# Expert 0's weight transposes moved up beside the norms that follow the second attention, and the down-projection matmuls respread over the slots of each expert chunk

A Trainium2 kernel in raw Bass, reviewed for correctness before it was run.

## The reference

~~~python
import numpy as np
import jax
import jax.numpy as jnp
def _softmax(x, axis=-1):
    return jax.nn.softmax(x, axis=axis)
def _gelu(x):
    return jax.nn.gelu(x, approximate=True)
def _silu(x):
    return jax.nn.silu(x)
def _sigmoid(x):
    return jax.nn.sigmoid(x)
def _layernorm(x, axis=-1, eps=1e-05):
    m = jnp.mean(x, axis=axis, keepdims=True)
    v = jnp.var(x, axis=axis, keepdims=True)
    return (x - m) / jnp.sqrt(v + eps)
def _scatter_add(tgt, idx, src, axis=0):
    return tgt.at[idx].add(src)
def _segment_sum(src, seg, n):
    return jax.ops.segment_sum(src, seg, n)
kernel_name = 'mk_flamingo_gated_d2_seqx_r8_3b3645'
def setup_inputs(seed: int=0):
    np.random.seed(seed)
    _w = jnp.asarray
    def _rec_inputs():
        import jax
        import jax.numpy as jnp
        _rk = jax.random.key(seed)
        x = 0.0002279 + 0.9999 * jax.random.normal(jax.random.fold_in(_rk, 1), (16, 100, 128), jnp.float32)
        _lenS = 100 - jax.random.randint(jax.random.fold_in(_rk, 7), (16,), 0, max(1, 100 // 4) + 1, jnp.int32)
        _lenS2 = 1444 - jax.random.randint(jax.random.fold_in(_rk, 8), (16,), 0, max(1, 1444 // 4) + 1, jnp.int32)
        _ctx_1024P = jax.random.normal(jax.random.fold_in(_rk, 11), (16, 16, 128), jnp.float32)
        _ctx_1024c = jax.random.dirichlet(jax.random.fold_in(_rk, 511), 0.3 * jnp.ones((16,), jnp.float32), (16, 1444))
        _ctx_1024t = jnp.einsum('bsk,bkd->bsd', _ctx_1024c, _ctx_1024P)
        _ctx_1024t = _ctx_1024t * jax.lax.rsqrt(jnp.mean(jnp.square(_ctx_1024t)) + 1e-12) * 0.953939
        ctx_1024 = -0.000125008 + 0.999885 * (_ctx_1024t + 0.3 * jax.random.normal(jax.random.fold_in(_rk, 611), (16, 1444, 128), jnp.float32))
        _g = jax.random.normal(jax.random.fold_in(_rk, 9001), (2, 2), jnp.float32)
        _g = jnp.sign(_g) * jnp.maximum(jnp.abs(_g), 1.0) + (_g == 0) * 1.0
        g_xattn = _g[0]
        g_ffn = _g[1]
        return (x, ctx_1024, g_xattn, g_ffn)
    x, ctx_1024, g_xattn, g_ffn = _rec_inputs()
    def _L0_xattn_setup():
        import jax, jax.numpy as jnp
        import numpy as np
        DIM = 128
        HEADS = 8
        DIM_HEAD = 64
        INNER = HEADS * DIM_HEAD
        EPS = 1e-05
        def layernorm(x, w, b):
            mu = jnp.mean(x, axis=-1, keepdims=True)
            var = jnp.var(x, axis=-1, keepdims=True)
            return (x - mu) * jax.lax.rsqrt(var + EPS) * w + b
        key = jax.random.key(seed)
        ks = jax.random.split(key, 7)
        b, n_media, n_lat = (16, 256, 64)
        x = jax.random.normal(ks[0], (b, n_media, DIM), dtype=jnp.float32)
        latents = jax.random.normal(ks[1], (b, n_lat, DIM), dtype=jnp.float32)
        ln_m_w = jnp.ones((DIM,), jnp.float32)
        ln_m_b = jnp.zeros((DIM,), jnp.float32)
        ln_l_w = jnp.ones((DIM,), jnp.float32)
        ln_l_b = jnp.zeros((DIM,), jnp.float32)
        Wq = jax.random.normal(ks[2], (DIM, INNER), dtype=jnp.float32) * DIM ** (-0.5)
        Wkv = jax.random.normal(ks[3], (DIM, 2 * INNER), dtype=jnp.float32) * DIM ** (-0.5)
        Wout = jax.random.normal(ks[4], (INNER, DIM), dtype=jnp.float32) * INNER ** (-0.5)
        return {'x': x, 'latents': latents, 'ln_m_w': ln_m_w, 'ln_m_b': ln_m_b, 'ln_l_w': ln_l_w, 'ln_l_b': ln_l_b, 'Wq': Wq, 'Wkv': Wkv, 'Wout': Wout}
    _L0_xattn_all = _L0_xattn_setup()
    _L0_xattn_in = {k: v for k, v in _L0_xattn_all.items() if k in ('ln_m_w', 'ln_m_b', 'ln_l_w', 'ln_l_b', 'Wq', 'Wkv', 'Wout')}
    del _L0_xattn_all
    def _L0_ffn_setup():
        import jax, jax.numpy as jnp
        import numpy as np
        D_MODEL = 128
        key = jax.random.key(seed)
        k_x, k_w, k_a1, k_a2 = jax.random.split(key, 4)
        x = jax.random.normal(k_x, (4, 256, D_MODEL), dtype=jnp.float32)
        weight = jax.random.normal(k_w, (D_MODEL, D_MODEL), dtype=jnp.float32) * 0.02
        aux_weight1 = jax.random.normal(k_a1, (D_MODEL, D_MODEL), dtype=jnp.float32) * 0.02
        aux_weight2 = jax.random.normal(k_a2, (D_MODEL, D_MODEL), dtype=jnp.float32) * 0.02
        bias = jnp.zeros((D_MODEL,), dtype=jnp.float32)
        return {'x': x, 'weight': weight, 'aux_weight1': aux_weight1, 'aux_weight2': aux_weight2, 'bias': bias}
    _L0_ffn_all = _L0_ffn_setup()
    _L0_ffn_in = {k: v for k, v in _L0_ffn_all.items() if k in ('weight', 'aux_weight1', 'aux_weight2', 'bias')}
    del _L0_ffn_all
    def _L1_xattn_setup():
        import jax, jax.numpy as jnp
        import numpy as np
        B, NQ, NK = (4, 256, 256)
        QDIM = CDIM = 128
        H, DH = (16, 64)
        SCALE = DH ** (-0.5)
        WSTD = 0.02
        key = jax.random.key(seed)
        ks = jax.random.split(key, 6)
        inner = H * DH
        return {'x': jax.random.normal(ks[0], (B, NQ, QDIM), dtype=jnp.float32), 'context': jax.random.normal(ks[1], (B, NK, CDIM), dtype=jnp.float32), 'Wq': jax.random.normal(ks[2], (inner, QDIM), dtype=jnp.float32) * WSTD, 'Wk': jax.random.normal(ks[3], (inner, CDIM), dtype=jnp.float32) * WSTD, 'Wv': jax.random.normal(ks[4], (inner, CDIM), dtype=jnp.float32) * WSTD, 'Wo': jax.random.normal(ks[5], (QDIM, inner), dtype=jnp.float32) * WSTD, 'bo': jnp.zeros((QDIM,), dtype=jnp.float32)}
    _L1_xattn_all = _L1_xattn_setup()
    _L1_xattn_in = {k: v for k, v in _L1_xattn_all.items() if k in ('Wq', 'Wk', 'Wv', 'Wo', 'bo')}
    del _L1_xattn_all
    def _L1_ffn_setup():
        import jax, jax.numpy as jnp
        import numpy as np
        EPS = float(jnp.finfo(jnp.float32).eps)
        TOP_K = 2
        def rmsnorm(x, w):
            return x * jax.lax.rsqrt(jnp.mean(x * x, axis=-1, keepdims=True) + EPS) * w
        B, T, D_IN, D_MODEL, D_FF, D_OUT, E = (8, 128, 128, 128, 512, 128, 8)
        STD = 0.02
        key = jax.random.key(seed)
        ks = jax.random.split(key, 8)
        return {'s': jax.random.normal(ks[0], (B, T, D_IN), dtype=jnp.float32), 'W_in': STD * jax.random.normal(ks[1], (D_MODEL, D_IN), dtype=jnp.float32), 'in_norm_w': jnp.ones((D_MODEL,), dtype=jnp.float32), 'Wr': STD * jax.random.normal(ks[2], (E, D_MODEL), dtype=jnp.float32), 'expert_bias': jnp.zeros((E,), dtype=jnp.float32), 'Wg': STD * jax.random.normal(ks[3], (E, D_FF, D_MODEL), dtype=jnp.float32), 'Wu': STD * jax.random.normal(ks[4], (E, D_FF, D_MODEL), dtype=jnp.float32), 'Wd': STD * jax.random.normal(ks[5], (E, D_MODEL, D_FF), dtype=jnp.float32), 'enorm_w': jnp.ones((E, D_MODEL), dtype=jnp.float32), 'out_norm_w': jnp.ones((D_MODEL,), dtype=jnp.float32), 'W_out': STD * jax.random.normal(ks[6], (D_OUT, D_MODEL), dtype=jnp.float32)}
    _L1_ffn_all = _L1_ffn_setup()
    _L1_ffn_in = {k: v for k, v in _L1_ffn_all.items() if k in ('W_in', 'in_norm_w', 'Wr', 'expert_bias', 'Wg', 'Wu', 'Wd', 'enorm_w', 'out_norm_w', 'W_out')}
    del _L1_ffn_all
    return {'x': x, 'ctx_1024': ctx_1024, 'g_xattn': g_xattn, 'g_ffn': g_ffn, 'L0_xattn_ln_m_w': _L0_xattn_in['ln_m_w'], 'L0_xattn_ln_m_b': _L0_xattn_in['ln_m_b'], 'L0_xattn_ln_l_w': _L0_xattn_in['ln_l_w'], 'L0_xattn_ln_l_b': _L0_xattn_in['ln_l_b'], 'L0_xattn_Wq': _L0_xattn_in['Wq'], 'L0_xattn_Wkv': _L0_xattn_in['Wkv'], 'L0_xattn_Wout': _L0_xattn_in['Wout'], 'L0_ffn_weight': _L0_ffn_in['weight'], 'L0_ffn_aux_weight1': _L0_ffn_in['aux_weight1'], 'L0_ffn_aux_weight2': _L0_ffn_in['aux_weight2'], 'L0_ffn_bias': _L0_ffn_in['bias'], 'L1_xattn_Wq': _L1_xattn_in['Wq'], 'L1_xattn_Wk': _L1_xattn_in['Wk'], 'L1_xattn_Wv': _L1_xattn_in['Wv'], 'L1_xattn_Wo': _L1_xattn_in['Wo'], 'L1_xattn_bo': _L1_xattn_in['bo'], 'L1_ffn_W_in': _L1_ffn_in['W_in'], 'L1_ffn_in_norm_w': _L1_ffn_in['in_norm_w'], 'L1_ffn_Wr': _L1_ffn_in['Wr'], 'L1_ffn_expert_bias': _L1_ffn_in['expert_bias'], 'L1_ffn_Wg': _L1_ffn_in['Wg'], 'L1_ffn_Wu': _L1_ffn_in['Wu'], 'L1_ffn_Wd': _L1_ffn_in['Wd'], 'L1_ffn_enorm_w': _L1_ffn_in['enorm_w'], 'L1_ffn_out_norm_w': _L1_ffn_in['out_norm_w'], 'L1_ffn_W_out': _L1_ffn_in['W_out']}
def reference(x, ctx_1024, g_xattn, g_ffn, L0_xattn_ln_m_w, L0_xattn_ln_m_b, L0_xattn_ln_l_w, L0_xattn_ln_l_b, L0_xattn_Wq, L0_xattn_Wkv, L0_xattn_Wout, L0_ffn_weight, L0_ffn_aux_weight1, L0_ffn_aux_weight2, L0_ffn_bias, L1_xattn_Wq, L1_xattn_Wk, L1_xattn_Wv, L1_xattn_Wo, L1_xattn_bo, L1_ffn_W_in, L1_ffn_in_norm_w, L1_ffn_Wr, L1_ffn_expert_bias, L1_ffn_Wg, L1_ffn_Wu, L1_ffn_Wd, L1_ffn_enorm_w, L1_ffn_out_norm_w, L1_ffn_W_out):
    import jax
    import jax.numpy as jnp
    def _L0_xattn_ref(x, latents, ln_m_w, ln_m_b, ln_l_w, ln_l_b, Wq, Wkv, Wout):
        import jax, jax.numpy as jnp
        import numpy as np
        DIM = 128
        HEADS = 8
        DIM_HEAD = 64
        INNER = HEADS * DIM_HEAD
        EPS = 1e-05
        def layernorm(x, w, b):
            mu = jnp.mean(x, axis=-1, keepdims=True)
            var = jnp.var(x, axis=-1, keepdims=True)
            return (x - mu) * jax.lax.rsqrt(var + EPS) * w + b
        scale = DIM_HEAD ** (-0.5)
        xn = layernorm(x, ln_m_w, ln_m_b)
        ln = layernorm(latents, ln_l_w, ln_l_b)
        b = xn.shape[0]
        q = ln @ Wq
        kv_input = jnp.concatenate([xn, ln], axis=-2)
        kv = kv_input @ Wkv
        k, v = jnp.split(kv, 2, axis=-1)
        def to_heads(t):
            return t.reshape(b, t.shape[1], HEADS, DIM_HEAD).transpose(0, 2, 1, 3)
        q, k, v = (to_heads(q) * scale, to_heads(k), to_heads(v))
        sim = jnp.einsum('bhid,bhjd->bhij', q, k)
        attn = jax.nn.softmax(sim, axis=-1)
        out = jnp.einsum('bhij,bhjd->bhid', attn, v)
        out = out.transpose(0, 2, 1, 3).reshape(b, out.shape[2], INNER)
        return out @ Wout
    def _L0_ffn_ref(x, weight, aux_weight1, aux_weight2, bias):
        import jax, jax.numpy as jnp
        import numpy as np
        D_MODEL = 128
        h = jnp.einsum('btc,cd->btd', x, weight)
        h = jnp.einsum('btc,cd->btd', h, aux_weight1)
        h = jnp.einsum('btc,cd->btd', h, aux_weight2)
        return jnp.tanh(h + bias)
    def _L1_xattn_ref(x, context, Wq, Wk, Wv, Wo, bo):
        import jax, jax.numpy as jnp
        import numpy as np
        B, NQ, NK = (4, 256, 256)
        QDIM = CDIM = 128
        H, DH = (16, 64)
        SCALE = DH ** (-0.5)
        WSTD = 0.02
        b, nq, _ = x.shape
        nk = context.shape[1]
        q = (x @ Wq.T).reshape(b, nq, H, DH)
        k = (context @ Wk.T).reshape(b, nk, H, DH)
        v = (context @ Wv.T).reshape(b, nk, H, DH)
        sim = jnp.einsum('bihd,bjhd->bhij', q, k) * SCALE
        attn = jax.nn.softmax(sim, axis=-1)
        out = jnp.einsum('bhij,bjhd->bihd', attn, v).reshape(b, nq, H * DH)
        return out @ Wo.T + bo
    def _L1_ffn_ref(s, W_in, in_norm_w, Wr, expert_bias, Wg, Wu, Wd, enorm_w, out_norm_w, W_out):
        import jax, jax.numpy as jnp
        import numpy as np
        EPS = float(jnp.finfo(jnp.float32).eps)
        TOP_K = 2
        def rmsnorm(x, w):
            return x * jax.lax.rsqrt(jnp.mean(x * x, axis=-1, keepdims=True) + EPS) * w
        B, T, _ = s.shape
        x = s.reshape(B * T, -1)
        h = rmsnorm(x @ W_in.T, in_norm_w)
        logits = h @ Wr.T
        _, idx = jax.lax.top_k(logits + expert_bias, TOP_K)
        sel = jnp.take_along_axis(logits, idx, axis=-1)
        g_topk = jax.nn.softmax(sel, axis=-1)
        N = logits.shape[0]
        gates = jnp.zeros_like(logits).at[jnp.arange(N)[:, None], idx].set(g_topk)
        out = jnp.zeros_like(h)
        for e in range(Wg.shape[0]):
            gate = jax.nn.silu(h @ Wg[e].T)
            up = h @ Wu[e].T
            oe = rmsnorm(gate * up @ Wd[e].T, enorm_w[e])
            out = out + gates[:, e:e + 1] * oe
        s_hat = rmsnorm(out, out_norm_w) @ W_out.T
        return s_hat.reshape(B, T, -1)
    x = x + jnp.tanh(g_xattn[0]) * _L0_xattn_ref(ctx_1024, _layernorm(x, axis=-1), L0_xattn_ln_m_w, L0_xattn_ln_m_b, L0_xattn_ln_l_w, L0_xattn_ln_l_b, L0_xattn_Wq, L0_xattn_Wkv, L0_xattn_Wout)
    x = x + jnp.tanh(g_ffn[0]) * _L0_ffn_ref(_layernorm(x, axis=-1), L0_ffn_weight, L0_ffn_aux_weight1, L0_ffn_aux_weight2, L0_ffn_bias)
    x = x + jnp.tanh(g_xattn[1]) * _L1_xattn_ref(_layernorm(x, axis=-1), ctx_1024, L1_xattn_Wq, L1_xattn_Wk, L1_xattn_Wv, L1_xattn_Wo, L1_xattn_bo)
    x = x + jnp.tanh(g_ffn[1]) * _L1_ffn_ref(_layernorm(x, axis=-1), L1_ffn_W_in, L1_ffn_in_norm_w, L1_ffn_Wr, L1_ffn_expert_bias, L1_ffn_Wg, L1_ffn_Wu, L1_ffn_Wd, L1_ffn_enorm_w, L1_ffn_out_norm_w, L1_ffn_W_out)
    return x
_drawn_inputs = setup_inputs
def setup_inputs(seed=0):
    import zlib
    import numpy as np
    out = dict(_drawn_inputs(seed))
    spreads = {'g_ffn': (-1.0, 0.6),
     'L0_xattn_ln_m_w': (1.0, 0.2),
     'L0_xattn_ln_m_b': (0.0, 0.1),
     'L0_xattn_ln_l_w': (1.0, 0.2),
     'L0_xattn_ln_l_b': (0.0, 0.28),
     'L0_ffn_bias': (0.0, 0.1),
     'L1_xattn_bo': (0.0, 0.1),
     'L1_ffn_in_norm_w': (1.0, 0.2),
     'L1_ffn_expert_bias': (0.0, 0.1),
     'L1_ffn_enorm_w': (1.0, 0.2),
     'L1_ffn_out_norm_w': (1.0, 0.2)}
    factors = {'L0_ffn_weight': 3.673,
     'L0_ffn_aux_weight1': 3.247,
     'L0_ffn_aux_weight2': 3.595,
     'L1_xattn_Wq': 8.0,
     'L1_xattn_Wk': 7.9}
    for name, (base, spread) in spreads.items():
        noise = np.random.default_rng([zlib.crc32(name.encode()), seed]).standard_normal(out[name].shape)
        drawn = base * np.exp(spread * noise) if base else spread * noise
        out[name] = jnp.asarray(drawn.astype(out[name].dtype))
    for name, factor in factors.items():
        out[name] = (out[name] * factor).astype(out[name].dtype)
    return out
~~~

## The kernel before

This version passed the check below.

Parts that the change does not touch are left out, as marked.

~~~python
from contextlib import ExitStack
import concourse.bass as bass
from concourse import mybir
F32 = mybir.dt.float32
F16 = mybir.dt.float16
ALU = mybir.AluOpType
ACT = mybir.ActivationFunctionType
AX = mybir.AxisListType
P = 128
B, NQ, C = 16, 100, 128
NK = 1444
KT = (NK + P - 1) // P
KLAST = NK - (KT - 1) * P
CH = NK // 4
DH = 64
LN_EPS = 1e-5
RMS_EPS = 1.1920928955078125e-07
E, FF = 8, 512
FT = FF // P
WSCALE = 256.0
GROUP = 4
class Layer:
# ... lines 23 to 53 left out
LOOPS = B // 2
# ... lines 55 to 61 left out
def flamingo_kernel(nc, a):
    ctx = ExitStack()
    with ctx:
        def sb(name, shape, dt=F32):
            return ctx.enter_context(nc.sbuf_tensor(name, shape, dt))
        def sem(name):
            return ctx.enter_context(nc.semaphore(name))
# ... lines 69 to 75 left out
        KW = (KT + 1) * P
        XThi = sb("XThi", [P, 2, KW], F16)
        XTlo = sb("XTlo", [P, 2, KW], F16)
        QW = L1.T * P
# ... lines 80 to 85 left out
        ZT = sb("ZT", [P, 2, QW])
# ... lines 87 to 126 left out
        LATC = slice(KT * P, KT * P + NQ)
        wraw = sb("wraw", [P, 48, C])
        wT = sb("wT", [P, 20, C])
        score = ctx.enter_context(nc.psum_tensor("score", [P, 4, 512], F32))
        turn = ctx.enter_context(nc.psum_tensor("turn", [P, 2, 512], F32))
        vbank = ctx.enter_context(nc.psum_tensor("vbank", [P, 512], F32))
        side = ctx.enter_context(nc.psum_tensor("side", [P, 512], F32))
        S = {n: sem(n) for n in """waited down_copied null_ready score_copied var_ready rstd_ready ms_ready coef_ready acc_ready act_ready ahi_ready alo_ready coef_step ctx_in0 ctx_in1 down_ready dve_chain
# ... lines 135 to 169 left out
        PREPARED = B + 1
# ... lines 171 to 174 left out
        GLUE = B // GROUP
        CHUNKS, UNITS = 8, 8 * FT
        NORM_PARAMS, PARAMS = 6, 6
        FIRST_WEIGHTS, WEIGHTS = 3, 10
# ... lines 179 to 197 left out
        FOLD = fold_groups()
        FOLDS = len(FOLD)
        FIRST_FOLDS = 3 + 2 * L0.heads // GROUP
# ... lines 201 to 204 left out
        def _(sp):
# ... lines 206 to 216 left out
            for at, n, src in ((0, 4, a["L0_xattn_Wq"].rearrange("c (k e) -> c k e", e=P)),
                               (4, 8, a["L0_xattn_Wkv"].rearrange("c (k e) -> c k e", e=P)),
                               (12, 4, a["L0_xattn_Wout"].rearrange("(k e) c -> e k c", e=P))):
                sp.dma_start(wraw[:, at:at + n, :], src).then_inc(S["first_weights_in"], 16)
            small_param(gin[:, 0:2], "g_xattn", "norm_params_in")
            small_param(gin[:, 2:4], "g_ffn", "norm_params_in")
# ... lines 223 to 225 left out
            for at, n, src in ((16, 8, a["L1_xattn_Wq"].rearrange("(k e) c -> e k c", e=P)),
                               (24, 8, a["L1_xattn_Wk"].rearrange("(k e) c -> e k c", e=P)),
                               (32, 8, a["L1_xattn_Wv"].rearrange("(k e) c -> e k c", e=P)),
                               (40, 8, a["L1_xattn_Wo"].rearrange("c (k e) -> c k e", e=P))):
                sp.dma_start(wraw[:, at:at + n, :], src).then_inc(S["weights_in"], 16)
            for s, w in enumerate(("L0_ffn_weight", "L0_ffn_aux_weight1", "L0_ffn_aux_weight2",
                                   "L1_ffn_W_in", "L1_ffn_W_out")):
# ... lines 233 to 240 left out
            for L in (L0, L1):
# ... lines 242 to 257 left out
                if L.lat:
                    sp.wait_ge(S["values_done"], prepared(L, LOOPS - 1, 1))
                    sp.wait_ge(S["piece_done"], every.at(L, LOOPS - 1, operands_complete(L, 1)))
                    load(c[1], 1)
            def load_expert(ep, e):
                for at, src in ((0, a["L1_ffn_Wg"][bass.ds(e, 1)].rearrange("a (k p) d -> p (a k) d", p=P)),
                                (4, a["L1_ffn_Wu"][bass.ds(e, 1)].rearrange("a (k p) d -> p (a k) d", p=P)),
                                (8, a["L1_ffn_Wd"][bass.ds(e, 1)].rearrange("a o (k p) -> o (a k) p", p=P))):
                    at += ep * 3 * FT
                    sp.dma_start(wraw[:, at:at + FT, :], src).then_inc(S[f"moe_in{ep}"], 16)
            sp.wait_ge(S["fold_done"], FOLDS)
            load_expert(0, 0)
            load_expert(1, 1)
            with sp.Fori(0, E // 2 - 1) as i:
                for ep in range(2):
                    sp.wait_ge(S["w_lo"], i * 6 + 3 * (ep + 1))
                    sp.sem_inc(S["waited"], 1)
                    load_expert(ep, 2 * i + 2 + ep)
            sp.wait_ge(S["w_lo"], 3 * (E - 1))
            load_expert(0, 0)
            sp.wait_ge(S["moe_in0"], 48 * (E // 2 + 1))
# ... lines 279 to 282 left out
        def _(pool):
            pool.sem_inc(S["alo_ready"], 1)
            nc.gpsimd.memset(raw[:, :, KT - 1, :], 0.0).then_inc(S["pad_ready"], 1)
            nc.gpsimd.memset(ident[:, :], 0.0).then_inc(S["ident_ready"], 1)
            pool.wait_ge(S["ident_ready"], 1)
            nc.gpsimd.affine_select(out=ident[:, :], in_=ident[:, :], compare_op=ALU.not_equal, fill=1.0, base=0,
# ... lines 289 to 302 left out
            def prepare(L, i, ahead, bq):
                par = ahead % 2
                X = raw[:, par, :, :]
                done = prepared(L, i, ahead)
                if L.lat:
# ... lines 308 to 316 left out
                    nc.gpsimd.tensor_tensor(X, X, lnmw[:, :].unsqueeze(1).to_broadcast([P, KT, C]),
                                            ALU.mult).then_inc(S["scaled"], 1)
                    pool.wait_ge(S["scaled"], prepared(L, i, ahead, 3))
                    nc.gpsimd.tensor_tensor(X, X, lnmb[:, :].unsqueeze(1).to_broadcast([P, KT, C]),
# ... lines 321 to 349 left out
            with pool.Fori(0, E // 2) as i:
                for J in range(CHUNKS + 2):
                    for f in range(FT):
                        if J < CHUNKS:
                            u = J * FT + f
                            pool.wait_ge(S["ahi_ready"], i * UNITS + u + 1)
                            nc.gpsimd.tensor_tensor(alo[:, J % 2, f, :], actf[:, u % 2, :], ahi[:, J % 2, f, :],
                                                    ALU.subtract).then_inc(S["alo_ready"], 1)
                        if J >= 2 and f == 2:
                            d = J % 2
# ... lines 360 to 364 left out
        def _(pe):
# ... lines 366 to 382 left out
            for s, m in enumerate((0, 3, 4)):
                tr(side[:, s * P:(s + 1) * P], Wsm[:, m, :], ident[:, :])
            tr(side[:, 3 * P:3 * P + E], Wsm[0:E, 5, :], ident[0:E, 0:E]).then_inc(S["small_ready"], 1)
            pe.wait_ge(S["small_done"], 1)
            mm(side[:, 0:P], Wsm[:, 1, :], WsmT[:, 0, :], start=True, stop=True).then_inc(S["small_ready"], 1)
            pe.wait_ge(S["small_done"], 2)
            mm(side[:, 0:P], Wf[:, 0, :], Wsm[:, 2, :], start=True, stop=True).then_inc(S["small_ready"], 1)
            pe.wait_ge(S["small_done"], 3)
            def glue_transposes(n):
                for k in range(GLUE):
                    pe.wait_ge(S["xq_ready"], n * GLUE + k + 1)
                    for s in range(GROUP):
                        b = k * GROUP + s
# ... lines 396 to 399 left out
            pe.wait_ge(S["null_ready"], 1)
            pe.wait_ge(S["glue_T_done"], GLUE)
            def attention(L):
                A0 = 0 if L.lat else L0.heads
# ... lines 404 to 466 left out
                def step(i, n, m):
# ... lines 468 to 482 left out
                    for kind, par, k in L.sched[n][1:]:
                        m += 1
                        if kind == "X":
                            if L.lat:
                                pe.wait_ge(S["normed"], prepared(L, i, 2 - par))
                            else:
                                pe.wait_ge(S[f"ctx_in{par}"], loaded(L, i, 2 - par))
                        piece(i, every.at(L, i, m), kind, par, k, 2 * i + (2 - par) if kind == "Q" else None)
                    if n <= L.N + 1:
                        values(i, n, cuts[1])
# ... lines 493 to 500 left out
                    for n in range(L.N):
                        m = step(i, n, m)
                for n in range(L.N, L.N + 3):
                    m = step(LOOPS - 1, n, m)
            attention(L0)
            glue_transposes(1)
            pe.wait_ge(S["glue_T_done"], 2 * GLUE)
            def token_matmul(weights):
                for k in range(GLUE):
                    for s in range(GROUP):
                        b = k * GROUP + s
                        last = mm(score[:NQ, k, s * P:(s + 1) * P], xqT[:, b * NQ:(b + 1) * NQ], weights,
                                  start=True, stop=True)
                    last.then_inc(S["token_mm"], 1)
            token_matmul(Wf[:, 1, :])
            glue_transposes(2)
            pe.wait_ge(S["glue_T_done"], 3 * GLUE)
            attention(L1)
            glue_transposes(3)
            pe.wait_ge(S["glue_T_done"], 4 * GLUE)
            token_matmul(WsmT[:, 1, :])
            glue_transposes(4)
            pe.wait_ge(S["glue_T_done"], 5 * GLUE)
            for b in range(B):
                last = mm(vbank[:NQ, b * E:(b + 1) * E], xqT[:, b * NQ:(b + 1) * NQ], WsmT[:, 3, 0:E],
                          start=True, stop=True)
            last.then_inc(S["logits_ready"], 1)
            def turn_weights(ep, k, value, arrived):
                pe.wait_ge(S[f"moe_in{ep}"], arrived)
                pe.wait_ge(S["w_lo"], value)
                for s in range(FT):
                    last = tr(side[:, s * P:(s + 1) * P], wraw[:, (ep * 3 + k) * FT + s, :], ident[:, :])
                last.then_inc(S["w_turned"], 1)
            for k in range(3):
                turn_weights(0, k, k, 48)
            pe.wait_ge(S["h_split"], 1)
            with pe.Fori(0, E // 2) as i:
                for J in range(CHUNKS + 1):
                    for f in range(FT):
                        if J < CHUNKS:
                            ep, j, u = J // 4, J % 4, J * FT + f
                            if u % (4 * FT) == 0:
                                pe.wait_ge(S["w_lo"], i * 6 + 3 * ep + 3)
                            pe.wait_ge(S["act_ready"], i * UNITS + u + 1)
                            cols = slice(j * 4 * NQ, (j + 1) * 4 * NQ)
                            for w in range(2):
                                out = score[:, (u % 2) * 2 + w, 0:4 * NQ]
                                wh, wl = (v[:, ep, w, f * P:(f + 1) * P] for v in (wThi, wTlo))
                                mm(out, wh, hThi[:, cols], start=True, stop=False)
                                mm(out, wh, hTlo[:, cols], start=False, stop=False)
                                last = mm(out, wl, hThi[:, cols], start=False, stop=True)
                            last.then_inc(S["gu_ready"], 1)
                        if J >= 1:
                            D, s = J - 1, f
                            ep = D // 4
                            if s == 0:
                                pe.wait_ge(S["alo_ready"], i * UNITS + D * FT + FT + 1)
                                pe.wait_ge(S["down_copied"], i * CHUNKS + D + 1)
                            toks = slice(s * NQ, (s + 1) * NQ)
                            out = turn[:NQ, D % 2, s * P:(s + 1) * P]
                            for g in range(FT):
                                dh, dl = (v[:, ep, 2, g * P:(g + 1) * P] for v in (wThi, wTlo))
                                ah, al = (v[:, D % 2, g, toks] for v in (ahi, alo))
                                mm(out, ah, dh, start=(g == 0), stop=False)
                                mm(out, ah, dl, start=False, stop=False)
                                last = mm(out, al, dh, start=False, stop=(g == FT - 1))
                            if s == GROUP - 1:
                                last.then_inc(S["down_ready"], 1)
                    if J < CHUNKS and J % 4 < 3:
                        ep, k = J // 4, J % 4
                        turn_weights(1 - ep, k, i * 6 + 3 * (ep + 1) + k, (i + 1 + ep) * 48)
            glue_transposes(5)
            pe.wait_ge(S["glue_T_done"], 6 * GLUE)
            token_matmul(WsmT[:, 2, :])
        @block.scalar
        def _(act):
            fn = nc.scalar.activation
            act.sem_inc(S["exp_done"], 1)
            act.sem_inc(S["z_scaled"], 1)
            act.sem_inc(S["down_copied"], 2)
            act.wait_ge(S["norm_params_in"], 16 * NORM_PARAMS)
            fn(gt[:, :], gin[:, :], ACT.Tanh).then_inc(S["gates_tanh"], 1)
            act.wait_ge(S["gates_tanh"], 1)
            for n, group in enumerate(FOLD):
                act.wait_ge(S["fold_ready"], n + 1)
                _, dst, scale, _ = group
                src = score[:, n % 4, :].rearrange("p (s c) -> p s c", c=P)
                fn(dst, src, ACT.Copy, scale=scale).then_inc(S["fold_done"], 1)
            act.wait_ge(S["small_ready"], 1)
            fn(WsmT[:, 0:3, :], side[:, 0:3 * P].rearrange("p (s c) -> p s c", c=P), ACT.Copy)
            fn(WsmT[:, 3, 0:E], side[:, 3 * P:3 * P + E], ACT.Copy).then_inc(S["small_done"], 1)
            for s in range(2):
                act.wait_ge(S["small_ready"], 2 + s)
                fn(Wf[:, s, :], side[:, 0:P], ACT.Copy).then_inc(S["small_done"], 1)
            def glue_copies(n):
                for k in range(GLUE):
                    act.wait_ge(S["glue_T_ready"], n * GLUE + k + 1)
                    fn(xqT[:, qcols(k)], score[:, k, 0:GROUP * NQ], ACT.Copy).then_inc(S["glue_T_done"], 1)
            glue_copies(0)
            act.wait_ge(S["glue_T_done"], GLUE)
            act.wait_ge(S["null_ready"], 1)
            def attention(L):
                def split_hi(kind, par, k, value):
                    act.wait_ge(S["piece_ready"], value)
                    if kind == "Q":
                        fn(QThi[:, par, qcols(k)], side[:, 0:GROUP * NQ], ACT.Copy).then_inc(S["piece_hi"], 1)
                    else:
                        cols = slice(k * GROUP * P, (k + 1) * GROUP * P)
                        fn(XThi[:, par, cols], side[:, :], ACT.Copy).then_inc(S["piece_hi"], 1)
                def values_hi(i, ahead, bq):
                    par = ahead % 2
# ... lines 612 to 615 left out
                    else:
                        act.wait_ge(S[f"ctx_in{par}"], loaded(L, i, ahead))
                    fn(Xhi[:, par, 0:KT, :], raw[:, par, :, :], ACT.Copy).then_inc(S["values_hi"], 1)
                act.wait_ge(S["zeros_ready"], 1)
                for m, (kind, par, k) in enumerate(L.prologue):
# ... lines 621 to 623 left out
                def step(i, n, m):
                    def pt_hi(groups):
                        for k in groups:
# ... lines 627 to 629 left out
                            w = min(GROUP, L.KT - k * GROUP) * P
                            fn(PThi[:, (n - 1) % 2, k * GROUP * P:k * GROUP * P + w],
                               turn[:, (n * L.groups + k) % 2, 0:w], ACT.Copy).then_inc(S["pt_hi"], 1)
                    if n <= L.N:
                        pt_hi(range(L.early))
# ... lines 635 to 638 left out
                    if n < L.N:
                        p = n % 2
                        act.wait_ge(S["negm_ready"], negm_c.at(L, i, n, 1))
                        for s, cols in enumerate((slice(0, NK), LATC)[:L.sums]):
                            last = fn(prob[:, p, cols], prob[:, p, cols], ACT.Exp, bias=negm[:, p:p + 1],
                                      accum_out=lsum[:, p, s:s + 1])
                        last.then_inc(S["exp_done"], 1)
                    if n <= L.N:
                        pt_hi(range(L.early, L.groups))
                    if n <= L.N + 1:
                        act.wait_ge(S["v_ready"], v_c.at(L, i, n, 1))
                        act.wait_ge(S["rinv_ready"], rinv_c.at(L, i, n))
                        fn(Zs[:, n % 2, :], vbank[:, 0:C], ACT.Copy, scale=rinv[:, n % 2:n % 2 + 1]).then_inc(S["z_scaled"], 1)
                    if n < L.N and n % L.T == L.values_at:
                        ahead = n // L.T + 1
                        values_hi(i, ahead, 2 * i + ahead)
                    return m
                with act.Fori(0, LOOPS) as i:
                    m = 0
                    for n in range(L.N):
                        m = step(i, n, m)
                for n in range(L.N, L.N + 3):
                    m = step(LOOPS - 1, n, m)
            attention(L0)
            glue_copies(1)
            for k in range(GLUE):
                act.wait_ge(S["ffn_biased"], k + 1)
                fn(tmp[:NQ, k * GROUP:(k + 1) * GROUP, :], tmp[:NQ, k * GROUP:(k + 1) * GROUP, :],
                   ACT.Tanh).then_inc(S["ffn_tanh"], 1)
            glue_copies(2)
            attention(L1)
            glue_copies(3)
            glue_copies(4)
            act.wait_ge(S["glue_T_done"], 5 * GLUE)
            fn(hThi[:, 0:B * NQ], xqT[:, 0:B * NQ], ACT.Copy).then_inc(S["h_hi"], 1)
            act.wait_ge(S["route_ready"], 1)
            fn(route[:NQ, 5, :], route[:NQ, 4, :], ACT.Exp).then_inc(S["route_exp"], 1)
            def weights_hi(ep, k, value):
                act.wait_ge(S["w_turned"], value)
                fn(wThi[:, ep, k, :], side[:, :], ACT.Copy, scale=WSCALE).then_inc(S["w_hi"], 1)
            for k in range(3):
                weights_hi(0, k, k + 1)
            with act.Fori(0, E // 2) as i:
                for J in range(CHUNKS + 2):
                    for f in range(FT):
                        if J < CHUNKS:
                            u = J * FT + f
                            act.wait_ge(S["gu_ready"], i * UNITS + u + 1)
                            fn(sil[:, u % 2, :], score[:, (u % 2) * 2, 0:4 * NQ], ACT.Silu,
                               scale=1.0 / WSCALE).then_inc(S["sil_ready"], 1)
                        if J >= 2 and f < 2:
                            D = J - 2
                            if f == 0:
                                act.wait_ge(S["down_ready"], i * CHUNKS + D + 3)
                                act.wait_ge(S["acc_ready"], i * CHUNKS + D + 1)
                                fn(dsb[:NQ, D % 2, :, :], turn[:NQ, D % 2, :].rearrange("p (s c) -> p s c", c=C),
                                   ACT.Copy).then_inc(S["down_copied"], 1)
                                act.wait_ge(S["down_copied"], i * CHUNKS + D + 3)
                            for s in (2 * f, 2 * f + 1):
                                last = fn(sqs[:NQ, D % 2, s, :], dsb[:NQ, D % 2, s, :], ACT.Square,
                                          scale=1.0 / WSCALE ** 2, accum_out=ssq[:NQ, D % 2, s:s + 1])
                            if f == 1:
                                last.then_inc(S["sq_ready"], 1)
                    if J < CHUNKS and J % 4 < 3:
                        ep, k = J // 4, J % 4
                        weights_hi(1 - ep, k, i * 6 + 3 * (ep + 1) + k + 1)
            glue_copies(5)
        @block.vector
        def _(dve):
# ... lines 708 to 721 left out
            mean, var = mvx[:NQ, :, 0], mvx[:NQ, :, 1]
            def norm_stats(src, before):
                for k in range(GLUE):
                    before(k)
                    for b in range(k * GROUP, (k + 1) * GROUP):
                        last = v.bn_stats(stat6[:NQ, b, :], src(b))
                link(last)
                for b in range(B):
                    last = v.bn_aggr(mvx[:NQ, b, :], stat6[:NQ, b, :])
                link(last)
            def ask_power(ins):
                ins.then_inc(S["var_ready"], 1)
                norms[0] += 1
            def apply(src, scale, weight=None):
                for k in range(GLUE):
                    for b in range(k * GROUP, (k + 1) * GROUP):
                        if weight is None:
                            last = v.tensor_scalar(xq[:NQ, b, :], src(b), mvx[:NQ, b, 0:1], scale[:, b:b + 1],
                                                   ALU.subtract, ALU.mult)
                        else:
                            last = v.scalar_tensor_tensor(out=xq[:NQ, b, :], in0=src(b), scalar=scale[:, b:b + 1],
                                                          in1=weight[:NQ, :], op0=ALU.mult, op1=ALU.mult)
                    last.then_inc(S["xq_ready"], 1)
            def layer_norm(src, before=lambda k: None):
                norm_stats(src, before)
                ask_power(v.tensor_scalar(s1, var, LN_EPS, None, ALU.add))
                dve.wait_ge(S["rstd_ready"], norms[0])
                apply(src, s2)
            def rms_norm(src, weight, before=lambda k: None):
                norm_stats(src, before)
                link(v.tensor_tensor(s3, mean, mean, ALU.mult))
                ask_power(v.scalar_tensor_tensor(out=s1, in0=var, scalar=RMS_EPS, in1=s3, op0=ALU.add, op1=ALU.add))
                dve.wait_ge(S["rstd_ready"], norms[0])
                apply(src, s2, weight)
            def row_stats(L, i, ahead, part):
                par = ahead % 2
                if part == 0:
                    dve.wait_ge(S[f"ctx_in{par}"], loaded(L, i, ahead))
                for t in range(5 * part, min(5 * part + 5, KT)):
                    last = v.bn_stats(stat6[:, t, :], raw[:, par, t, :])
                if part == 2:
                    last.then_inc(S["stat_step"], 1)
            def stats(L, i, ahead):
                done = prepared(L, i, ahead)
                dve.wait_ge(S["stat_step"], prepared(L, i, ahead, 2) - 1)
                dve.sem_inc(S["waited"], 1)
                for t in range(KT):
                    last = v.bn_aggr(mv[:, t, :], stat6[:, t, :])
                last.then_inc(S["stat_step"], 1)
                dve.wait_ge(S["stat_step"], prepared(L, i, ahead, 2))
                dve.wait_ge(S["normed"], done - 1)
                v.tensor_scalar(nmean_k[:, :], mv[:, :, 0], -1.0, None, ALU.mult)
                v.tensor_scalar(var_k[:, :], mv[:, :, 1], LN_EPS, None, ALU.add).then_inc(S["stats_ready"], 1)
            xv = x[:NQ, 1:, :]
            def latents(b):
                return x[:NQ, b + 1, :]
            dve.wait_ge(S["x_in"], 16)
            norm_stats(latents, lambda k: None)
            ask_power(v.tensor_scalar(s1, var, LN_EPS, None, ALU.add))
            for part in range(3):
                row_stats(L0, 0, 0, part)
            dve.wait_ge(S["rstd_ready"], 1)
            link(v.tensor_copy(s4, s2))
            link(v.tensor_tensor(s3, var, s4, ALU.mult))
            link(v.tensor_tensor(s3, s3, s4, ALU.mult))
            ask_power(v.tensor_scalar(s1, s3, LN_EPS, None, ALU.add))
            stats(L0, 0, 0)
            dve.wait_ge(S["rstd_ready"], 2)
            link(v.tensor_tensor(s3, s2, s4, ALU.mult))
            dve.wait_ge(S["norm_params_in"], 16 * NORM_PARAMS)
            for b in range(B):
                last = v.tensor_scalar(xq[:NQ, b, :], latents(b), mvx[:NQ, b, 0:1], s3[:, b:b + 1],
                                       ALU.subtract, ALU.mult)
            link(last)
# ... lines 796 to 815 left out
            def attention(L):
                def split_lo(kind, par, k, value):
                    dve.wait_ge(S["piece_hi"], value)
                    if kind == "Q":
                        v.tensor_tensor(QTlo[:, par, qcols(k)], side[:, 0:GROUP * NQ], QThi[:, par, qcols(k)],
                                        ALU.subtract).then_inc(S["piece_done"], 1)
                    else:
                        cols = slice(k * GROUP * P, (k + 1) * GROUP * P)
                        v.tensor_tensor(XTlo[:, par, cols], side[:, :], XThi[:, par, cols],
                                        ALU.subtract).then_inc(S["piece_done"], 1)
                for m, (kind, par, k) in enumerate(L.prologue):
                    split_lo(kind, par, k, split.prologue(L, m) + 1)
# ... lines 828 to 832 left out
                def pt_lo(i, n, k):
# ... lines 834 to 836 left out
                    v.tensor_tensor(PTlo[:, (n - 1) % 2, out], turn[:, (n * L.groups + k) % 2, 0:w],
                                    PThi[:, (n - 1) % 2, out], ALU.subtract).then_inc(S["pt_lo"], 1)
                def step(i, n, m):
                    p, q = n % 2, (n - 1) % 2
# ... lines 841 to 844 left out
                    dve.wait_ge(S["piece_ready"], every.at(L, i, m) + 1)
                    v.tensor_copy(ZT[:, par, k * P:(k + 1) * P], side[:, 0:P]).then_inc(S["piece_done"], 1)
                    if n <= L.N:
                        pt_lo(i, n, 0)
# ... lines 849 to 859 left out
                    for kind, par, k in L.sched[n][1:]:
# ... lines 861 to 863 left out
                        else:
                            dve.wait_ge(S["piece_ready"], every.at(L, i, m) + 1)
                            xb = x[:NQ, bass.ds(2 * i + k, 1), :].rearrange("p a c -> p (a c)")
                            v.tensor_tensor(xb, side[:NQ, 0:C], xb, ALU.add).then_inc(S["piece_done"], 1)
                    if n <= L.N:
                        dve.wait_ge(S["z_scaled"], z_c.at(L, i, n))
# ... lines 870 to 895 left out
            dve.wait_ge(S["values_done"], prepared(L0, LOOPS - 1, 2))
            layer_norm(latents)
            for k in range(GLUE):
                part = tmp[:NQ, k * GROUP:(k + 1) * GROUP, :]
                dve.wait_ge(S["token_mm"], k + 1)
                ps = score[:NQ, k, :].rearrange("p (s c) -> p s c", c=C)
                v.tensor_tensor(part, ps, fbias[:NQ, :].unsqueeze(1).to_broadcast([NQ, GROUP, C]),
                                ALU.add).then_inc(S["ffn_biased"], 1)
            def ffn_out(k):
                part = tmp[:NQ, k * GROUP:(k + 1) * GROUP, :]
                xk = xv[:, k * GROUP:(k + 1) * GROUP, :]
                dve.wait_ge(S["ffn_tanh"], k + 1)
                link(v.scalar_tensor_tensor(out=xk, in0=part, scalar=gt[:NQ, 2:3], in1=xk, op0=ALU.mult, op1=ALU.add))
            layer_norm(latents, ffn_out)
            dve.wait_ge(S["xq_ready"], 3 * GLUE)
            link(v.tensor_tensor(xv, xv, over(obias[:NQ, :]), ALU.add))
            attention(L1)
            dve.wait_ge(S["piece_done"], every.at(L1, LOOPS - 1, len(L1.flat + L1.tail)))
            layer_norm(latents)
            rms_norm(lambda b: score[:NQ, b // GROUP, b % GROUP * C:(b % GROUP + 1) * C], innw,
                     lambda k: dve.wait_ge(S["token_mm"], GLUE + k + 1))
            dve.wait_ge(S["h_hi"], 1)
            v.tensor_tensor(hTlo[:, 0:B * NQ], xqT[:, 0:B * NQ], hThi[:, 0:B * NQ], ALU.subtract).then_inc(S["h_split"], 1)
            R = [route[:NQ, k, :].rearrange("p (b e) -> p b e", e=E) for k in range(8)]
            st = [small[:NQ, k, :] for k in range(8)]
            def each(s):
                return s.unsqueeze(2).to_broadcast([NQ, B, E])
            io = iota8[:NQ, :].unsqueeze(1).to_broadcast([NQ, B, E])
            dve.wait_ge(S["logits_ready"], 1)
            link(v.tensor_copy(R[0], vbank[:NQ, 0:B * E].rearrange("p (b e) -> p b e", e=E)))
            link(v.tensor_tensor(R[1], R[0], ebias[:NQ, :].unsqueeze(1).to_broadcast([NQ, B, E]), ALU.add))
            for pick in (2, 3):
                link(v.reduce_max(st[0], R[1], AX.X))
                link(v.tensor_tensor(R[6], R[1], each(st[0]), ALU.is_equal))
                link(v.tensor_tensor(R[7], R[6], io, ALU.mult))
                link(v.tensor_reduce(st[1], R[7], AX.X, ALU.min))
                link(v.tensor_tensor(R[pick], io, each(st[1]), ALU.is_equal))
                link(v.scalar_tensor_tensor(out=R[1], in0=R[pick], scalar=-3.0e38, in1=R[1], op0=ALU.mult, op1=ALU.add))
            link(v.tensor_tensor(R[2], R[2], R[3], ALU.add))
            link(v.tensor_scalar(R[3], R[2], -1.0, 3.0e38, ALU.add, ALU.mult))
            link(v.tensor_tensor(R[3], R[3], R[0], ALU.add))
            link(v.reduce_max(st[0], R[3], AX.X))
            link(v.tensor_tensor(R[6], R[0], each(st[0]), ALU.subtract))
            link(v.tensor_tensor(R[6], R[6], R[2], ALU.mult))
            v.tensor_copy(R[4], R[6]).then_inc(S["route_ready"], 1)
            dve.wait_ge(S["route_exp"], 1)
            link(v.tensor_tensor(R[5], R[5], R[2], ALU.mult))
            link(v.reduce_sum(st[0], R[5], AX.X))
            link(v.reciprocal(st[1], st[0]))
            link(v.tensor_tensor(R[0], R[5], each(st[1]), ALU.mult))
            link(v.memset(tmp[:NQ, :, :], 0.0))
            def weights_lo(ep, k, value):
                dve.wait_ge(S["w_hi"], value)
                v.scalar_tensor_tensor(out=wTlo[:, ep, k, :], in0=side[:, :], scalar=WSCALE, in1=wThi[:, ep, k, :],
                                       op0=ALU.mult, op1=ALU.subtract).then_inc(S["w_lo"], 1)
            for k in range(3):
                weights_lo(0, k, k + 1)
            with dve.Fori(0, E // 2) as i:
                for J in range(CHUNKS + 3):
                    for f in range(FT):
                        if J < CHUNKS:
                            u = J * FT + f
                            dve.wait_ge(S["sil_ready"], i * UNITS + u + 1)
                            dve.wait_ge(S["alo_ready"], i * UNITS + max(u, 1))
                            v.tensor_tensor(actf[:, u % 2, :], score[:, (u % 2) * 2 + 1, 0:4 * NQ], sil[:, u % 2, :],
                                            ALU.mult).then_inc(S["act_ready"], 1)
                            dve.wait_ge(S["act_ready"], i * UNITS + u + 3)
                            if f == 0:
                                dve.wait_ge(S["down_ready"], i * CHUNKS + J + 1)
                            v.tensor_copy(ahi[:, J % 2, f, :], actf[:, u % 2, :]).then_inc(S["ahi_ready"], 1)
                        if J >= 3:
                            D, j = J - 3, (J - 3) % 4
                            e = 2 * i + D // 4
                            d = D % 2
                            base = i * (2 * CHUNKS) + 2 * D
                            if f == 0:
                                dve.wait_ge(S["coef_ready"], i * CHUNKS + D + 1)
                                gate = route[:NQ, 0, :].rearrange("p (b e) -> p b e", e=E)[:, j * 4:(j + 1) * 4, bass.ds(e, 1)]
                                v.scalar_tensor_tensor(out=coef[:NQ, d, 2, :].unsqueeze(2),
                                                       in0=coef[:NQ, d, 1, :].unsqueeze(2), scalar=1.0 / WSCALE ** 2,
                                                       in1=gate, op0=ALU.mult, op1=ALU.mult).then_inc(S["coef_step"], 1)
                                dve.wait_ge(S["coef_step"], base + 1)
                            last = v.scalar_tensor_tensor(
                                out=term[:NQ, d, f, :], in0=dsb[:NQ, d, f, :], scalar=coef[:NQ, d, 2, f:f + 1],
                                in1=enw[:NQ, bass.ds(e, 1), :].rearrange("p a c -> p (a c)"), op0=ALU.mult, op1=ALU.mult)
                            if f == 3:
                                last.then_inc(S["coef_step"], 1)
# ... lines 983 to 985 left out
                        if 2 <= J < CHUNKS + 2 and f == 1:
                            dve.wait_ge(S["sq_ready"], i * CHUNKS + J - 1)
                            v.tensor_scalar(coef[:NQ, J % 2, 0, :], ssq[:NQ, J % 2, :], 1.0 / C, RMS_EPS, ALU.mult,
                                            ALU.add).then_inc(S["ms_ready"], 1)
                    if J < CHUNKS and J % 4 < 3:
                        ep, k = J // 4, J % 4
                        weights_lo(1 - ep, k, i * 6 + 3 * (ep + 1) + k + 1)
            dve.wait_ge(S["acc_ready"], E // 2 * CHUNKS + 2)
            rms_norm(lambda b: tmp[:NQ, b, :], outnw)
            for k in range(GLUE):
                dve.wait_ge(S["token_mm"], 2 * GLUE + k + 1)
                xk = xv[:, k * GROUP:(k + 1) * GROUP, :]
                last = v.scalar_tensor_tensor(out=xk, in0=score[:NQ, k, :].rearrange("p (s c) -> p s c", c=C),
                                              scalar=gt[:NQ, 3:4], in1=xk, op0=ALU.mult, op1=ALU.add)
            last.then_inc(S["x_final"], 1)
_INS = ['x', 'ctx_1024', 'g_xattn', 'g_ffn', 'L0_xattn_ln_m_w', 'L0_xattn_ln_m_b', 'L0_xattn_ln_l_w',
# ... lines 1002 to 1005 left out
_OUTS = [((B, NQ, C), 'float32')]
def kernel(**inputs):
# ... lines 1008 to 1013 left out
    for name in _INS:
        a = _np.ascontiguousarray(inputs[name])
        arrays[f"in_{name}_dram"] = a
        args[name] = nc.dram_tensor(f"in_{name}_dram", a.shape, _mybir.dt.from_np(a.dtype), kind="ExternalInput").ap()
    for i, (shape, dtype) in enumerate(_OUTS):
        dt = _mybir.dt.from_np(_np.dtype(dtype))
        args["out"] = nc.dram_tensor(f"out_{i}_dram", shape, dt, kind="ExternalOutput").ap()
# ... lines 1021 to 1024 left out
~~~

## The change

The change takes the transposing and fp16 hi/lo splitting of expert 0's three weight matrices off the critical path in front of the expert loop. PE, ScalarE and VectorE do two of them around the layer norm after the second attention and the third around the RMS norm; for the first and the third, VectorE's part runs in the time VectorE would otherwise spend waiting for the reciprocal square root, through a new `meanwhile` hook. Inside the expert loop the four down-projection groups of a chunk are issued in slots 1, 2 and 3 instead of one per slot. This puts the gate/up matmuls of a chunk's slot 1, like those of slot 0, ahead of the wait for the split activations.

~~~diff
--- before.py
+++ after.py
@@ -515,25 +515,26 @@
             token_matmul(Wf[:, 1, :])
             glue_transposes(2)
             pe.wait_ge(S["glue_T_done"], 3 * GLUE)
             attention(L1)
+            def turn_weights(ep, k, value, arrived):
+                pe.wait_ge(S[f"moe_in{ep}"], arrived)
+                pe.wait_ge(S["w_lo"], value)
+                for s in range(FT):
+                    last = tr(side[:, s * P:(s + 1) * P], wraw[:, (ep * 3 + k) * FT + s, :], ident[:, :])
+                last.then_inc(S["w_turned"], 1)
+            turn_weights(0, 0, 0, 48)
+            turn_weights(0, 1, 1, 48)
             glue_transposes(3)
             pe.wait_ge(S["glue_T_done"], 4 * GLUE)
             token_matmul(WsmT[:, 1, :])
+            turn_weights(0, 2, 2, 48)
             glue_transposes(4)
             pe.wait_ge(S["glue_T_done"], 5 * GLUE)
             for b in range(B):
                 last = mm(vbank[:NQ, b * E:(b + 1) * E], xqT[:, b * NQ:(b + 1) * NQ], WsmT[:, 3, 0:E],
                           start=True, stop=True)
             last.then_inc(S["logits_ready"], 1)
-            def turn_weights(ep, k, value, arrived):
-                pe.wait_ge(S[f"moe_in{ep}"], arrived)
-                pe.wait_ge(S["w_lo"], value)
-                for s in range(FT):
-                    last = tr(side[:, s * P:(s + 1) * P], wraw[:, (ep * 3 + k) * FT + s, :], ident[:, :])
-                last.then_inc(S["w_turned"], 1)
-            for k in range(3):
-                turn_weights(0, k, k, 48)
             pe.wait_ge(S["h_split"], 1)
             with pe.Fori(0, E // 2) as i:
                 for J in range(CHUNKS + 1):
                     for f in range(FT):
@@ -549,10 +550,10 @@
                                 mm(out, wh, hThi[:, cols], start=True, stop=False)
                                 mm(out, wh, hTlo[:, cols], start=False, stop=False)
                                 last = mm(out, wl, hThi[:, cols], start=False, stop=True)
                             last.then_inc(S["gu_ready"], 1)
-                        if J >= 1:
-                            D, s = J - 1, f
+                        for s in ((), (0,), (1,), (2, 3))[f] if J >= 1 else ():
+                            D = J - 1
                             ep = D // 4
                             if s == 0:
                                 pe.wait_ge(S["alo_ready"], i * UNITS + D * FT + FT + 1)
                                 pe.wait_ge(S["down_copied"], i * CHUNKS + D + 1)
@@ -666,19 +667,20 @@
                 fn(tmp[:NQ, k * GROUP:(k + 1) * GROUP, :], tmp[:NQ, k * GROUP:(k + 1) * GROUP, :],
                    ACT.Tanh).then_inc(S["ffn_tanh"], 1)
             glue_copies(2)
             attention(L1)
+            def weights_hi(ep, k, value):
+                act.wait_ge(S["w_turned"], value)
+                fn(wThi[:, ep, k, :], side[:, :], ACT.Copy, scale=WSCALE).then_inc(S["w_hi"], 1)
+            weights_hi(0, 0, 1)
+            weights_hi(0, 1, 2)
             glue_copies(3)
+            weights_hi(0, 2, 3)
             glue_copies(4)
             act.wait_ge(S["glue_T_done"], 5 * GLUE)
             fn(hThi[:, 0:B * NQ], xqT[:, 0:B * NQ], ACT.Copy).then_inc(S["h_hi"], 1)
             act.wait_ge(S["route_ready"], 1)
             fn(route[:NQ, 5, :], route[:NQ, 4, :], ACT.Exp).then_inc(S["route_exp"], 1)
-            def weights_hi(ep, k, value):
-                act.wait_ge(S["w_turned"], value)
-                fn(wThi[:, ep, k, :], side[:, :], ACT.Copy, scale=WSCALE).then_inc(S["w_hi"], 1)
-            for k in range(3):
-                weights_hi(0, k, k + 1)
             with act.Fori(0, E // 2) as i:
                 for J in range(CHUNKS + 2):
                     for f in range(FT):
                         if J < CHUNKS:
@@ -741,17 +743,19 @@
                         else:
                             last = v.scalar_tensor_tensor(out=xq[:NQ, b, :], in0=src(b), scalar=scale[:, b:b + 1],
                                                           in1=weight[:NQ, :], op0=ALU.mult, op1=ALU.mult)
                     last.then_inc(S["xq_ready"], 1)
-            def layer_norm(src, before=lambda k: None):
+            def layer_norm(src, before=lambda k: None, meanwhile=lambda: None):
                 norm_stats(src, before)
                 ask_power(v.tensor_scalar(s1, var, LN_EPS, None, ALU.add))
+                meanwhile()
                 dve.wait_ge(S["rstd_ready"], norms[0])
                 apply(src, s2)
-            def rms_norm(src, weight, before=lambda k: None):
+            def rms_norm(src, weight, before=lambda k: None, meanwhile=lambda: None):
                 norm_stats(src, before)
                 link(v.tensor_tensor(s3, mean, mean, ALU.mult))
                 ask_power(v.scalar_tensor_tensor(out=s1, in0=var, scalar=RMS_EPS, in1=s3, op0=ALU.add, op1=ALU.add))
+                meanwhile()
                 dve.wait_ge(S["rstd_ready"], norms[0])
                 apply(src, s2, weight)
             def row_stats(L, i, ahead, part):
                 par = ahead % 2
@@ -910,11 +914,16 @@
             dve.wait_ge(S["xq_ready"], 3 * GLUE)
             link(v.tensor_tensor(xv, xv, over(obias[:NQ, :]), ALU.add))
             attention(L1)
             dve.wait_ge(S["piece_done"], every.at(L1, LOOPS - 1, len(L1.flat + L1.tail)))
-            layer_norm(latents)
+            def weights_lo(ep, k, value):
+                dve.wait_ge(S["w_hi"], value)
+                v.scalar_tensor_tensor(out=wTlo[:, ep, k, :], in0=side[:, :], scalar=WSCALE, in1=wThi[:, ep, k, :],
+                                       op0=ALU.mult, op1=ALU.subtract).then_inc(S["w_lo"], 1)
+            layer_norm(latents, meanwhile=lambda: weights_lo(0, 0, 1))
+            weights_lo(0, 1, 2)
             rms_norm(lambda b: score[:NQ, b // GROUP, b % GROUP * C:(b % GROUP + 1) * C], innw,
-                     lambda k: dve.wait_ge(S["token_mm"], GLUE + k + 1))
+                     lambda k: dve.wait_ge(S["token_mm"], GLUE + k + 1), meanwhile=lambda: weights_lo(0, 2, 3))
             dve.wait_ge(S["h_hi"], 1)
             v.tensor_tensor(hTlo[:, 0:B * NQ], xqT[:, 0:B * NQ], hThi[:, 0:B * NQ], ALU.subtract).then_inc(S["h_split"], 1)
             R = [route[:NQ, k, :].rearrange("p (b e) -> p b e", e=E) for k in range(8)]
             st = [small[:NQ, k, :] for k in range(8)]
@@ -943,14 +952,8 @@
             link(v.reduce_sum(st[0], R[5], AX.X))
             link(v.reciprocal(st[1], st[0]))
             link(v.tensor_tensor(R[0], R[5], each(st[1]), ALU.mult))
             link(v.memset(tmp[:NQ, :, :], 0.0))
-            def weights_lo(ep, k, value):
-                dve.wait_ge(S["w_hi"], value)
-                v.scalar_tensor_tensor(out=wTlo[:, ep, k, :], in0=side[:, :], scalar=WSCALE, in1=wThi[:, ep, k, :],
-                                       op0=ALU.mult, op1=ALU.subtract).then_inc(S["w_lo"], 1)
-            for k in range(3):
-                weights_lo(0, k, k + 1)
             with dve.Fori(0, E // 2) as i:
                 for J in range(CHUNKS + 3):
                     for f in range(FT):
                         if J < CHUNKS:
~~~

## The check

The check is the build for the chip, then a run in the instruction-level simulator with its race detector on. The run must end, and the outputs must be finite and agree with the reference within bounds. The ways it can end:

A. it passes
B. a data race: two accesses to the same memory (SBUF, PSUM or DRAM) that nothing orders, a PSUM bank conflict among them
C. a semaphore race: a wait that different increments can meet, or an increment or clear that is not ordered with a wait and can change what the wait sees
D. deadlock or hang: instructions wait on each other for ever, whether the build finds the cycle, the simulator stops, or the run times out
E. NaN or inf turns up in an output or on the way
F. wrong values: finite, but they differ from the reference by more than the check allows
G. a read of memory that was never written or still holds another tile's data, or an access out of bounds
H. the build refuses the kernel: no space, an operand or instruction that the hardware rules do not allow, or a check of the builder such as low-precision accumulation
I. the chip stops the program with an error

## The review, before the run

**PSUM bank `side` at the join with attention (least trusted).** In attention, PE writes each piece into `side`. VectorE is the last reader and reports with `piece_done`. The visible calls, `piece(i, every.at(L, i, m), ...)` on PE against `every.at(L, i, m) + 1` on VectorE, indicate that PE waits for earlier pieces before writing a new one. Nothing visible makes it wait after the final one.

The last step is n = L.N + 2. `values` runs only for `n <= L.N + 1`, so the final PE work is the output projection. VectorE consumes it with `v.tensor_tensor(xb, side[:NQ, 0:C], xb, ALU.add).then_inc(S["piece_done"], 1)`.

Before the change, PE next ran `glue_transposes(3)`, which waits `xq_ready >= 3 * GLUE + 1`. VectorE raises that only after `dve.wait_ge(S["piece_done"], every.at(L1, LOOPS - 1, len(L1.flat + L1.tail)))`. That chain also protected the later `turn_weights`.

Now PE goes straight to `turn_weights(0, 0, 0, 48)`, which has two waits:
- `w_lo >= 0` is always true.
- `moe_in0 >= 48` is met by three loads that SP issues after its L1 context loads and `fold_done >= FOLDS`. None of these depends on the final `piece_done`, and they should land well before attention ends.

So four transposes overwrite `side[:, 0:512]` while VectorE may still be reading `side[:NQ, 0:128]` for batch 15. VectorE must wait for `piece_ready` before it starts, and PE needs no wait at all. This is an unordered write after read in one PSUM bank and quadrant. The Trainium skill's PSUM page says such a PE write and VectorE read are not arbitrated and must be ordered by semaphore per bank and quadrant. The hidden lines could close this, for example with a trailing `piece_done` wait in PE's attention. The explicit final wait on VectorE gives no sign of a twin on PE.

**Later uses of `side`.** The second transpose waits `w_lo >= 1` and the third `w_lo >= 2`. Each of those follows the ScalarE copy and the VectorE subtract of the previous matrix. Safe.

**Deadlock in the new order.**
- PE turn 0 gives `w_turned` = 1, ScalarE gives `w_hi` = 1, and VectorE's `meanwhile` gives `w_lo` = 1.
- Turn 1 and `weights_hi(0, 1, 2)` follow. VectorE applies the norm and then runs `weights_lo(0, 1, 2)`.
- PE's glue transposes need `xq_ready`, which is raised before that call.
- Turn 2 follows `token_matmul`. ScalarE reaches it after `glue_copies(3)`, and VectorE after the RMS statistics.

There is no cycle.

**Counts into the loop.** `w_turned`, `w_hi` and `w_lo` still enter the loop at 3. PE's `i * 6 + 3 * ep + 3` and SP's `i * 6 + 3 * (ep + 1)` still fit. SP may reload `wraw` slot 0 earlier, but only once `w_lo` = 3, after all three transposes. Safe.

**`wThi` / `wTlo`.** ScalarE writes hi after `w_turned`, which follows all of PE's attention. VectorE writes lo after `w_hi`. PE's loop reads them after `w_lo >= 3`. Safe.

**`meanwhile` and the norms.** The statistic `s1` is already handed over, and the inserted instruction touches only `side`, `wThi` and `wTlo`. Safe.

**Respread down projection.**
- The slots `((), (0,), (1,), (2, 3))` cover s = 0..3 once and in order. The `alo_ready` and `down_copied` waits stay before s = 0.
- `down_ready` still rises once per chunk, at s = 3.
- Chunk D finishes in PE step D + 1. ScalarE needs it in step D + 2, and so does VectorE before it reuses `ahi`. No cycle.
- `ep` is set again before each use.

**Shapes, numerics, build.** The same instructions with the same operands are moved. No new rule is touched. If the `side` overlap went unreported, batch 15's attention output could be corrupted.

Chances: A 8%, B 84%, C 2%, D 2%, E 0.5%, F 2%, G 0.5%, H 0.5%, I 0.5%.

Forecast: B

## The result

The version failed with a data race.

~~~text
PsumBankConflict: PSUM bank conflict (core 0): DVE READ(side) and the earlier PE WRITE(side) both use PSUM bank 7, partitions 0-31, and nothing orders them: the earlier instruction is PE instruction #21851 and engine DVE is only synchronized with PE instructions through #21847. Two engines may not access one 2048-byte PSUM bank within the same 32-partition quadrant at the same time, reads included and whether or not their bytes overlap (here partitions 0-127 on PE and 0-99 on DVE): the bank is one single-ported RAM per partition and the hardware does not arbitrate. On trn2 the NEFF runs to completion and NRT reports TRAINIUM_NC_ERROR_TYPE_PSUM_COLLISION (NRT_EXEC_COMPLETED_WITH_ERR, code 1004), a colliding read can return corrupted data and a colliding Activation or DVE write is mostly dropped; measured for every pairing of a PE write, an Activation read or write and a DVE read or write in one block, clean across quadrants and across banks. Order the two with a semaphore wait, or put them on different banks. (neuron-cc's scheduler fences such pairs, in a pass concourse does not run; Tile serializes the accesses to each PSUM bank.)
Prior Instruction I-5087 :  PE Matmult out=[dt.float32@side_set+384:[[512, 128], [1, 128]]] in=[dt.float32@ident_set:[[128, 128], [1, 128]], dt.float32@wraw_set+384:[[6144, 128], [1, 128]]] start_tensor_calc=True stop_tensor_calc=True is_transpose=True tile_size=(128, 128) tile_position=(0, 0)  update:S[w_turned]++1
Current Instruction I-9393 : DVE TensorTensor wait:S[piece_ready]>=564 out=[dt.float32@x_set+2048:[[2176, 100], [1, 128]]] in=[dt.float32@side_set:[[512, 100], [1, 128]], dt.float32@x_set+2048:[[2176, 100], [1, 128]]] op=AluOpType.add  update:S[piece_done]++1
~~~

## The repair

A later version passed the same check. Against the failing version:

~~~diff
--- before.py
+++ after.py
@@ -516,18 +516,19 @@
             glue_transposes(2)
             pe.wait_ge(S["glue_T_done"], 3 * GLUE)
             attention(L1)
             def turn_weights(ep, k, value, arrived):
                 pe.wait_ge(S[f"moe_in{ep}"], arrived)
                 pe.wait_ge(S["w_lo"], value)
                 for s in range(FT):
                     last = tr(side[:, s * P:(s + 1) * P], wraw[:, (ep * 3 + k) * FT + s, :], ident[:, :])
                 last.then_inc(S["w_turned"], 1)
+            pe.wait_ge(S["piece_done"], every.at(L1, LOOPS - 1, len(L1.flat + L1.tail)))
             turn_weights(0, 0, 0, 48)
             turn_weights(0, 1, 1, 48)
             glue_transposes(3)
             pe.wait_ge(S["glue_T_done"], 4 * GLUE)
             token_matmul(WsmT[:, 1, :])
             turn_weights(0, 2, 2, 48)
             glue_transposes(4)
             pe.wait_ge(S["glue_T_done"], 5 * GLUE)
             for b in range(B):
~~~

## Why

**What the tool caught.** The two printed instructions can be identified from their addresses.

- The earlier PE write goes to `side_set+384` from `wraw_set+384` and updates `w_turned`. In the printed lines only `turn_weights` raises that semaphore. 384 is 3 * 128, so the source is `wraw[:, 3, :]`, which is `(ep * 3 + k) * FT + s` with ep = 0, k = 0, s = 3. It is the last transpose of `turn_weights(0, 0, 0, 48)`; the expert loop transposes the same slot again, but only after `h_split`, which VectorE raises after the add.
- The VectorE read adds `side[:NQ, 0:128]` into `x_set+2048`. A row of `x` is 2176 = 17 * 128 elements, and 2048 is 16 * 128, so the slot is `x[:, 16, :]`. Since `latents(b)` is `x[:NQ, b + 1, :]`, that is batch 15. With `bass.ds(2 * i + k, 1)` and i = LOOPS - 1 = 7, k is 2. It is the last output-projection add of the second attention.

**Why nothing orders them.** VectorE waits for `piece_ready` from PE, so it is ordered after the projection matmul. PE then continues into the moved lines:

`turn_weights(0, 0, 0, 48)`

Its two waits are `moe_in0 >= 48`, raised by DMAs, and `w_lo >= 0`, which always holds. Neither depends on the add. The message says VectorE is synchronized with PE only through #21847, while the write is #21851. The gap of four fits the `FT` = 4 transposes issued after the last synchronized instruction.

The bank is 7 because `score` takes four banks, `turn` two and `vbank` one, and `side` comes next. The reported transpose writes columns 384-511, which the add does not read; the bank is shared, and that is enough. The first transpose of the same call, s = 0, writes columns 0-127, which are the very bytes the add needs.

**Why the earlier version passed.** PE left `attention(L1)` into `glue_transposes(3)`, which waits for `xq_ready` to pass `3 * GLUE`. VectorE raises it past that value only after its own wait on the final `piece_done`. The later `turn_weights` calls inherited that order. Moving two of them above the glue removed it for the first without replacing it.

**The repair.** The one added line is

`pe.wait_ge(S["piece_done"], every.at(L1, LOOPS - 1, len(L1.flat + L1.tail)))`

It uses the same expression VectorE already waits on before `layer_norm(latents)`, so it covers the last add. PE may now start these transposes into `side` only once that read has completed. This is a real ordering and therefore a cure; it does not merely quiet the detector. The second and third `turn_weights` calls need nothing more, since `w_lo >= 1` and `w_lo >= 2` follow VectorE's subtract on the previous matrix. The wait adds no cycle, because VectorE reaches that add without any expert weight, and the passing run agrees.

The new `meanwhile` hook, the moved `weights_hi` and `weights_lo`, and the slot tuple `((), (0,), (1,), (2, 3))` are unchanged in the passing version. They have no part in the fault.

**Not settled.** The body of PE's `piece` and the derivation of 564 lie in lines left out above. The run stopped at the conflict, so whether the outputs would have been wrong was not run.

## On a chip

Yes, harm is possible. The Trainium skill's PSUM page says that a TensorE write and a VectorE read on one bank and quadrant at the same time are not arbitrated, that the run ends with status 1004, and that the colliding read mostly gets wrong data. The code also lets the first transpose overwrite the columns the add has yet to read, which would spoil batch 15 even without a same-cycle collision; how the two fall in time on a chip is not shown.

## The review in hindsight

The review named the cause, the place and the letter. The deciding step was to ask what PE still waits for once `turn_weights` stands directly after `attention(L1)`: "`w_lo >= 0` is always true", and `moe_in0` comes from loads independent of the final `piece_done`. It also traced the old protection through `glue_transposes(3)`, `xq_ready` and VectorE's explicit final wait, and so showed exactly which ordering the move had dropped.

It also predicted the victim correctly: `side[:NQ, 0:128]` for batch 15.

It relied on unseen lines for how `piece` orders successive pieces, and said so, naming a hidden line that could have rescued the kernel: a trailing `piece_done` wait in PE's attention. The run shows there was none, and the repair puts that wait right after attention.

One small difference: it called the hazard a write after read. In the simulated order the PE write came first and the read was the access reported. The cause is the same, and no real flaw follows from it.

## What to carry to other kernels

When work on a shared PSUM bank is moved earlier, list the waits it used to stand behind and find which of them carried the ordering for that bank, even indirectly through another engine's progress. Check the first use after a loop or phase separately: a wait such as `w_lo >= 0` orders nothing, and the writer needs a wait that follows the completion of the previous phase's last reader, directly or through another engine. Compare by bank and quadrant, since the reported pair touched different columns.
